# A change to a kernel

A Trainium2 kernel in raw Bass. Each change is traced through the code before it is run; then its result is given, and at the end why.

## The inputs

From the reference program:

~~~python
kernel_name = 'mk_adj_preln_d2_adj_r2_c246d4'
~~~

The reference program's inputs, by name, type and shape:

~~~text
x: float32 [32, 256, 512]
adj: float32 [256, 256]
L0_gnn_W_lang: float32 [512, 512]
L0_gnn_W_grav: float32 [512, 512]
L0_gnn_W_V: float32 [512, 512]
L0_gnn_W_O: float32 [512, 512]
L0_gnn_gate_logit: float32 []
L0_gnn_log_sigma: float32 []
L1_gnn_bias: float32 [512]
~~~

## The kernel

This version passes the check below. Parts that the changes do not touch are left out, as marked.

~~~python
from contextlib import ExitStack
import concourse.bass as bass
from concourse import mybir
F32 = mybir.dt.float32
F32R = mybir.dt.float32r
ALU = mybir.AluOpType
ACT = mybir.ActivationFunctionType
P = 128
LN_EPS = 1e-5
EPS = 1e-8
def adjacency_block(nc, x, adj, w_lang_t, w_grav_t, w_v, w_o_t, gate_logit, log_sigma, bias, out):
    B, N, D = x.shape
    DC = D // P
    NC = N // P
# ... lines 15 to 17 left out
    assert (D, N) == (512, 256) and PAIRS % 2 == 0 and PAIRS >= 4 and DC == C == 4
    x_pairs = x.rearrange("(p g) (k r) d -> p r (g k) d", g=GP, r=P)
    out_pairs = out.rearrange("(p g) (k r) d -> p r (g k) d", g=GP, r=P)
    with ExitStack() as ctx:
        def sb(name, shape, dt=F32):
            return ctx.enter_context(nc.sbuf_tensor(name, shape, dt))
        def hi_lo(name, shape):
            return [sb(name + "_hi", shape, F32R), sb(name + "_lo", shape, F32R)]
        def sem(name):
            return ctx.enter_context(nc.semaphore(name))
        RING = 4
        ring = [ctx.enter_context(nc.psum_tensor(f"ring{j}", [P, 512], F32)) for j in range(RING)]
        gram = [[ctx.enter_context(nc.psum_tensor(f"gram{b}{k}", [P, 2, N], F32)) for k in range(NC)] for b in range(GP)]
        flat = lambda bank: bank[:].rearrange("p k n -> p (k n)")
        k_turned = [gram[b][0] for b in range(GP)]
        L, G = 0, 1
        PLACES = [(name, j) for name in ("yl_lo", "yg_lo", "x1_ready", "v_lo") for j in range(4)]
# ... lines 35 to 37 left out
        assert len(PLACES) % RING == 0
        def place_of(name, j):
            return PLACES.index((name, j))
        ident = sb("ident", [P, P])
# ... lines 42 to 44 left out
        adj_raw = sb("adj_raw", [P, NC, N])
        mask = sb("mask", [P, NC, N])
        adj2 = hi_lo("adj2", [P, NC, N])
        bias_b = sb("bias_b", [P, D])
        scal = sb("scal", [P, 12])
        GATE, LSIG, E_GATE, SIGMA, DEN, W_L, W_G, TWO_S2, INV, NEG_INV = range(10)
        a_form = [hi_lo("a_lang", [P, DC, D]), hi_lo("a_grav", [P, DC, D])]
        w_vo = hi_lo("w_vo", [P, DC, D]) + [sb("w_vo_half", [P, DC, D], F32R)]
        x_in = [sb(f"x_in{i}", [P, C, D]) for i in range(2)]
        x1 = sb("x1", [P, C, D])
        h = sb("h", [P, C, D])
        hT = hi_lo("hT", [P, DC, C * P])
        y = hi_lo("y", [P, 2, DC, C * P])
        v = hi_lo("v", [P, C, D])
        kernels = sb("kernels", [P, 2 * GP, NC * N])
        kl = [kernels[:, b].rearrange("p (k n) -> p k n", k=NC) for b in range(GP)]
        kg = [kernels[:, GP + b].rearrange("p (k n) -> p k n", k=NC) for b in range(GP)]
        q_sb = sb("q_sb", [P, C, 2 * N])
        kT = [hi_lo(f"kT{b}", [P, NC, N]) for b in range(GP)]
        h1s = hi_lo("h1s", [P, C, D])
        sq_mem = nc.dram_tensor("sq_mem", [GP, P, NC], F32).ap()
        rn_mem = nc.dram_tensor("rn_mem", [P, C], F32).ap()
        sq_in = [q_sb[:, 0, b * N:(b + 1) * N] for b in range(GP)]
# ... lines 68 to 70 left out
        unused = adj_raw[:].rearrange("p k n -> p (k n)").bitcast(mybir.dt.bfloat16).rearrange("p (a c n) -> p a c n", a=2, c=C)
# ... lines 72 to 76 left out
        mv0, mv1 = sb("mv0", [P, C, 2]), sb("mv1", [P, C, 2])
        ve0, rs0, nm0 = col("ve0"), col("rs0"), col("nm0")
        ve1, rs1, nm1 = col("ve1"), col("rs1"), col("nm1")
        nrm2, nrm2c, rn, sq = col("nrm2"), col("nrm2c"), col("rn"), col("sq")
        sum_l, sum_g = col("sum_l"), col("sum_g")
        deg_l, degc_l, inv_l, fac_l = col("deg_l"), col("degc_l"), col("inv_l"), col("fac_l")
        degc_g, inv_g, fac_g = col("degc_g"), col("inv_g"), col("fac_g")
        raw = [kernels, x1]
# ... lines 85 to 92 stand in the diff
            c_wv_hi c_wv_lo c_wo_hi c_wo_lo mm_wvo c_vo_hi c_vo_lo c_vo_half
            stat0 var0 rstd0 norm0 h_ready mm_t hT_hi hT_lo
            mm_yl yl_hi yl_lo mm_yg yg_hi yg_lo mm_v v_hi v_lo
            mm_q q_copied mm_s dg_l dg_g nrm_c rn_ready kl_mask kl_sum
            put_sq ld_sq put_rn ld_rn y_lin y_dist kg_exp kg_sum
            col_l col_g kg_scaled k_ready mm_kt kT_hi kT_lo
            mm_o x1_ready stat1 var1 rstd1 norm1 h1_f h1_hi h1_lo x1_bias mm_l out_ready""".split()
        S = {n: sem(n) for n in names}
        KIND = "lg"
        def after(eng, name, per, p, n):
            value = per * p + n
            if isinstance(value, int) and value <= 0:
# ... lines 105 to 109 left out
        def pairs(eng, one_pair, last_pair):
            one_pair(0, 0, first=True)
            later_pairs(eng, one_pair, last_pair)
        def later_pairs(eng, one_pair, last_pair):
            with eng.Fori(0, (PAIRS - 2) // 2) as turn:
                one_pair(2 * turn + 1, 1)
                one_pair(2 * turn + 2, 0)
            last_pair()
# ... lines 118 to 129 stand in the diff
            ("x1_ready", 1): (flat(gram[1][1]), ("y_lin", GP, LAST, 2)),
            ("x1_ready", 2): (flat(gram[0][0]), ("kT_lo", GP, LAST, 1)),
            ("x1_ready", 3): (flat(gram[1][0]), ("kT_lo", GP, LAST, 2)),
            ("out_ready", 0): (ring[1][:], ("v_lo", C, LAST, 2)),
            ("out_ready", 1): (ring_bank("out_ready", 1), ("out_ready", C, LAST, 2)),
            ("out_ready", 2): (flat(gram[0][1]), ("x1_ready", C, LAST, 1)),
            ("out_ready", 3): (flat(gram[1][1]), ("x1_ready", C, LAST, 2)),
        }
        def is_last(q):
            return isinstance(q, int) and q == LAST
# ... lines 140 to 143 left out
        def affine_h1(eng, q, cs=range(C), half=0):
            after(eng, "norm1", 1, q, half + 1)
            standing_alone(eng)
            for c in cs:
                eng.tensor_scalar(h[:, c, :], x1_of(q)[:, c, :], rs1[:, c:c + 1], nm1[:, c:c + 1],
                                  ALU.mult, ALU.add).then_inc(S["h1_f"], 1)
        block = ctx.enter_context(nc.Block())
        @block.sync
        def _(sp):
# ... lines 153 to 170 stand in the diff
                def put_squares(b):
                    after(sp, "dg_g", C, p, NC * (b + 1))
                    sp.dma_start(sq_mem[b], sq[:, NC * b:NC * (b + 1)]).then_inc(S["put_sq"], 16)
                def bring_squares(b):
                    after(sp, "put_sq", 16 * GP, p, 16 * (b + 1))
                    sp.dma_start(sq_in[b], sq_mem[b].rearrange("r k -> (r k)").unsqueeze(0).broadcast_to([P, N])).then_inc(S["ld_sq"], 16)
                put_squares(0)
                bring_squares(0)
                put_squares(1)
                after(sp, "rn_ready", 1, p, 1)
                sp.dma_start(rn_mem, rn[:]).then_inc(S["put_rn"], 16)
                bring_squares(1)
                after(sp, "put_rn", 16, p, 16)
                sp.dma_start(rn_in, rn_mem.rearrange("r c -> (r c)").unsqueeze(0).broadcast_to([P, GP * N])).then_inc(S["ld_rn"], 16)
            def store(q, c):
                after(sp, "out_ready", C, q + 1, c + 1)
                sp.dma_start(out_pairs[q][:, c, :], x1_of(q)[:, c, :]).then_inc(S[f"st_out_{c}"], 16)
            def one_pair(p, par, first=False):
                if not first:
                    for c in range(C):
                        after(sp, "x_moved", C, p - 1, c + 1)
# ... lines 192 to 201 left out
            pairs(sp, one_pair, last_pair)
            for c in range(C):
                sp.wait_ge(S[f"st_out_{c}"], 16 + 16 * PAIRS)
        @block.tensor
        def _(pe):
            def product(dst, lhs, rhs, terms, then=None, passes=((0, 0), (0, 1), (1, 0))):
                for t in range(terms):
                    for a, b in passes:
                        mm = pe.matmul(dst, lhs(a, t), rhs(b, t), start=(t == 0 and (a, b) == passes[0]),
                                       stop=(t == terms - 1 and (a, b) == passes[-1]))
                if then is not None:
                    mm.then_inc(S[then], 1)
            def bank(reader, j, p, prior=None):
                place = place_of(reader, j)
                name, j = PLACES[(place - RING) % len(PLACES)]
# ... lines 217 to 240 stand in the diff
                                          f(a_form[kind][0][:, i, j * P:(j + 1) * P]), ident[:])
                    mm.then_inc(S["mm_low_" + KIND[kind]], 1)
            def turn_h_chunk(p, j):
                if j == 0:
                    after(pe, "h_ready", C, p + 1, C)
                dst = bank("hT_lo", j, p)
                for c in range(C):
                    mm = pe.transpose(dst[:, c * P:(c + 1) * P], h[:, c, j * P:(j + 1) * P], ident[:])
                mm.then_inc(S["mm_t"], 1)
            def project_y(p, kind, js=range(DC)):
                for j in js:
                    name = f"y{KIND[kind]}_lo"
                    dst = bank(name, j, p)
                    if kind == L and j == 0:
                        after(pe, "v_lo", C, p - 1, C)
                    a_hi, a_lo = a_form[kind]
                    for t in range(DC):
                        if kind == L and j == 0:
                            after(pe, "hT_hi", DC, p, t + 1)
                        pe.matmul(dst, a_hi[:, t, j * P:(j + 1) * P], hT[0][:, t, :], start=(t == 0), stop=False)
                    for t in range(j + 1):
                        mm = pe.matmul(dst, a_lo[:, t, j * P:(j + 1) * P], hT[0][:, t, :], start=False, stop=(t == j))
                    mm.then_inc(S[f"mm_y{KIND[kind]}"], 1)
            def project_v(p, js, first):
                for j in js:
                    dst = bank("v_lo", j, p, ("c_vo_lo", 0, 0, DC) if first and j < 3 else None)
                    product(dst, lambda a, t: hT[a][:, t, j * P:(j + 1) * P], lambda b, t: w_vo[b][:, t, :], DC, "mm_v",
                            ((0, 0), (0, 1), (1, 2)))
            def gram_products(p, b):
# ... lines 270 to 273 left out
                at = slice(b * N, (b + 1) * N)
                for k in range(NC):
                    c = NC * b + k
                    product(gram[b][k][:], lambda a, t: hT[a][:, t, c * P:(c + 1) * P], lambda a, t: y[a][:, :, t, at], DC, "mm_q")
            def mirror(p, b):
                after(pe, "q_copied", C, p, NC * (b + 1))
                for k in range(NC):
                    for kind in (G, L):
                        for j in range(NC):
                            at = kind * N + k * P
                            mm = pe.matmul(gram[b][k][:, kind, j * P:(j + 1) * P], q_sb[:, NC * b + j, at:at + P], ident[:],
                                           is_transpose=True, start=False, stop=True, skip_group_check=True)
                mm.then_inc(S["mm_s"], 1)
            def turn_k(q, bs=range(GP)):
                for b in bs:
                    after(pe, "k_ready", GP, q, b + 1)
                    for m in range(NC):
                        for k in range(NC):
                            mm = pe.transpose(k_turned[b][:, m, k * P:(k + 1) * P], kl[b][:, k, m * P:(m + 1) * P], ident[:])
                    mm.then_inc(S["mm_kt"], 1)
            def free_bank(name, j, p):
                if is_last(p) and (name, j) == ("out_ready", 3):
                    return bank(name, j, p, ("v_lo", C, p, 4))
                if is_last(p) and (name, j) == ("out_ready", 1):
                    return bank(name, j, p, ("v_lo", C, p, 1))
                if not is_last(p - 1):
                    return bank(name, j, p)
                dst, read = LAST_BANKS[name, j]
                after(pe, *read)
                return dst
            def attend(p, js=range(C)):
                for j in js:
                    b, k = divmod(j, NC)
                    dst = free_bank("x1_ready", j, p)
                    after(pe, "kT_lo", GP, p - 1, b + 1)
                    after(pe, "v_lo", C, p - 1, NC * (b + 1))
                    product(dst, lambda a, t: kT[b][a][:, t, k * P:(k + 1) * P], lambda a, t: v[a][:, NC * b + t, :], NC, "mm_o")
            def convolve(p, j, passes):
                b, m = divmod(j, NC)
                dst = free_bank("out_ready", j, p)
# ... lines 314 to 333 stand in the diff
                    attend(p)
                gram_products(p, 0)
                if first:
                    pe.wait_ge(S["c_inexact"], 2)
                gram_products(p, 1)
                mirror(p, 0)
                if first:
                    pe.wait_ge(S["c_vo_half"], DC)
# ... lines 342 to 346 left out
                for name, j in TURNS_AND_OUTPUTS:
                    if name == "hT_lo":
                        turn_h_chunk(p, j)
                    elif not first:
                        convolve(p, j, passes)
            def last_pair(passes):
                project_y(LAST, L)
                project_y(LAST, G, (0, 1, 2))
                turn_k(LAST - 1)
                project_y(LAST, G, (3,))
# ... lines 357 to 366 left out
                project_v(LAST, (2, 3), False)
                turn_k(LAST)
                convolve(LAST, 0, passes)
                attend(PAIRS, (0, 1))
                convolve(LAST, 1, passes)
                attend(PAIRS, (2, 3))
                convolve(LAST, 2, passes)
                convolve(LAST, 3, passes)
# ... lines 375 to 385 stand in the diff
                for c in range(C):
                    mm = pe.transpose(GRAMS[j][:, c * P:(c + 1) * P], h[:, c, j * P:(j + 1) * P], ident[:])
                mm.then_inc(S["mm_t"], 1)
            form_low(G)
# ... lines 390 to 396 stand in the diff
            pe.wait_ge(S["c_inexact"], 3)
            flag = pe.value_load(is_inexact[0:1, 0:1])
            with pe.If(flag == 0):
                later(((0, 0), (0, 1)))
            with pe.Else():
                later(((0, 0), (0, 1), (1, 0)))
        @block.scalar
        def _(act):
            def round_hi(dst, src, done):
                act.activation(dst, src, ACT.Copy).then_inc(S[done], 1)
            def split_hi(p, made, place, dst, done, js=range(4)):
                for j in js:
                    after(act, made, 4, p, j + 1)
                    round_hi(dst[:, j, :], ring_bank(place, j), done)
            def split_y(p, kind, js):
                n = KIND[kind]
                split_hi(p, f"mm_y{n}", f"y{n}_lo", y[0][:, kind], f"y{n}_hi", js)
            def halve(p, made, bank, js=range(DC)):
                for j in js:
                    after(act, made, DC, p, j + 1)
                    act.activation(hT[0][:, j, :], bank(j), ACT.Copy, scale=0.5).then_inc(S["hT_hi"], 1)
            def normalise_h(p, par):
                after(act, "norm0", 1, p, 1)
                after(act, "mm_t", DC, p - 1, DC)
                if not (isinstance(p, int) and p < 2):
                    after(act, "h1_lo", C, p - 2, C)
                for c in range(C):
                    act.activation(h[:, c, :], x_in[par][:, c, :], ACT.Relu, bias=nm0[:, c:c + 1],
                                   scale=rs0[:, c:c + 1]).then_inc(S["h_ready"], 1)
            def normalise_h1(q, cs=range(C), half=0):
                after(act, "norm1", 1, q, half + 1)
                if is_last(q):
                    after(act, "mm_l", C, q - 1, cs[-1] + 1)
                for c in cs:
                    h1 = dict(bias=nm1[:, c:c + 1], scale=rs1[:, c:c + 1])
                    act.activation(h1s[0][:, c, :], x1_of(q)[:, c, :], ACT.Relu, **h1).then_inc(S["h1_hi"], 1)
                    if is_last(q) and half == 0:
                        act.activation(h[:, c, :], x1_of(q)[:, c, :], ACT.Relu, **h1).then_inc(S["h1_f"], 1)
            def copy_q(p, cs):
                for c in cs:
# ... lines 437 to 440 left out
                    act.activation(q_sb[:, c, :], GRAMS[c], ACT.Copy).then_inc(S["q_copied"], 1)
            def clamp_distance(q, b):
                after(act, "y_lin", GP, q, b + 1)
                for k in range(NC):
                    c = NC * b + k
                    act.activation(kg[b][:, k, :], kg[b][:, k, :], ACT.Relu, bias=sq[:, c:c + 1]).then_inc(S["y_dist"], 1)
            def gauss(q, b):
                after(act, "y_dist", C, q, NC * (b + 1))
                act.activation(kg[b][:], kg[b][:], ACT.Exp, scale=scal[:, NEG_INV:NEG_INV + 1]).then_inc(S["kg_exp"], 1)
            def scale_g(q, b):
                after(act, "col_g", 3 * GP, q, 3 * (b + 1))
                for k in range(NC):
                    c = NC * b + k
                    act.activation(kg[b][:, k, :], kg[b][:, k, :], ACT.Copy, scale=fac_g[:, c:c + 1]).then_inc(S["kg_scaled"], 1)
            def kernel_hi(q, bs=range(GP)):
# ... lines 456 to 465 stand in the diff
                    round_hi(a_form[kind][0][:, i, i * P:D], GRAMS[i][:, i * P:D], f"a_{KIND[kind]}_hi")
            def form_low(kind):
# ... lines 468 to 492 stand in the diff
                    round_hi(w_vo[0][:, j, :], ring_bank("x1_ready", j), "c_vo_hi")
                    act.activation(w_vo[2][:, j, :], ring_bank("x1_ready", j), ACT.Copy, scale=0.5).then_inc(S["c_vo_half"], 1)
                copy_q(0, range(C))
            def kernel_and_y(p):
                q = p - 1
                split_y(p, L, (0, 1))
                scale_g(q, 0)
                split_y(p, L, (2,))
                scale_g(q, 1)
                split_y(p, L, (3,))
                split_y(p, G, (0, 1, 2))
                kernel_hi(q)
                split_y(p, G, (3,))
# ... lines 506 to 522 left out
            def last_pair():
# ... lines 524 to 538 left out
                for b in range(GP):
                    normalise_h1(LAST, (NC * b, NC * b + 1), half=b)
            pairs(act, one_pair, last_pair)
        @block.vector
        def _(dve):
            def rest_lo(dst, src, hi, done):
                dve.tensor_tensor(dst, src, f(hi), ALU.subtract).then_inc(S[done], 1)
            def split_lo(p, made, place, dst, done, js=range(4)):
                for j in js:
                    after(dve, made, 4, p, j + 1)
                    rest_lo(dst[1][:, j, :], ring_bank(place, j), dst[0][:, j, :], done)
            def split_y(p, kind, js):
                n = KIND[kind]
                for j in js:
                    after(dve, f"y{n}_hi", DC, p, j + 1)
                    rest_lo(y[1][:, kind, j, :], ring_bank(f"y{n}_lo", j), y[0][:, kind, j, :], f"y{n}_lo")
            def twice_rest(p, bank, js=range(DC)):
                for j in js:
                    after(dve, "hT_hi", DC, p, j + 1)
                    dve.scalar_tensor_tensor(out=hT[1][:, j, :], in0=f(hT[0][:, j, :]), scalar=-2.0, in1=bank(j),
                                             op0=ALU.mult, op1=ALU.add).then_inc(S["hT_lo"], 1)
            def statistics(src, st, made, cs):
                for c in cs:
                    dve.bn_stats(st[:, c, :], src[:, c, :]).then_inc(S[made], 1)
            def load_statistics(p, par, cs):
                for c in cs:
                    after(dve, f"ld_x_{c}", 16, p, 16)
                    statistics(x_in[par], st0, "stat0", (c,))
            def mean_variance(p, st, mv, made, var, cs=range(C)):
                after(dve, made, C, p, cs[-1] + 1)
                standing_alone(dve)
                for c in cs:
                    dve.bn_aggr(mv[:, c, :], st[:, c, :]).then_inc(S[var], 1)
            def shift(p, mv, rs, nm, rstd, norm, cs=range(C), half=0):
                after(dve, rstd, 2, p, 2 * half + 2)
                at = slice(cs[0], cs[-1] + 1)
                dve.scalar_tensor_tensor(out=nm[:, at], in0=mv[:, at, 0], scalar=-1.0, in1=rs[:, at],
                                         op0=ALU.mult, op1=ALU.mult).then_inc(S[norm], 1)
            def diagonals(p, b):
                after(dve, "mm_s", GP, p, b + 1)
                for kind, dst, scale, done in ((G, sq, 0.5, "dg_g"), (L, nrm2, 1.0, "dg_l")):
                    for k in range(NC):
                        c = NC * b + k
                        dve.tensor_tensor_reduce(unused[:, kind, c, :], gram[b][k][:, kind, k * P:(k + 1) * P], ident[:], scale, 0.0,
                                                 ALU.mult, ALU.add, dst[:, c:c + 1]).then_inc(S[done], 1)
            by_chunk = lambda row: row.rearrange("p (k r) -> p k r", r=P)
            def mask_cosine(p, b):
                for k in range(NC):
                    ins = dve.scalar_tensor_tensor(out=kl[b][:, k, :], in0=gram[b][k][:, L, :], scalar=0.0, in1=mask[:, k, :],
                                                   op0=ALU.max, op1=ALU.mult)
                ins.then_inc(S["kl_mask"], 1)
            def sum_cosine(p):
                after(dve, "ld_rn", 16, p, 16)
                for c in range(C):
                    b, k = divmod(c, NC)
                    after(dve, "kl_mask", GP, p, b + 1)
                    dve.tensor_tensor_reduce(by_chunk(kl[b][:, k, :]), by_chunk(kl[b][:, k, :]), rn_row[b], 1.0, 0.0,
                                             ALU.mult, ALU.add, sum_l[:, c:c + 1]).then_inc(S["kl_sum"], 1)
            def factor_l(p):
                n = 4
                after(dve, "kl_sum", C, p, C)
                dve.tensor_tensor(deg_l[:], rn[:], sum_l[:], ALU.mult).then_inc(S["col_l"], 1)
# ... lines 601 to 605 left out
                dve.scalar_tensor_tensor(out=fac_l[:], in0=inv_l[:], scalar=scal[:, W_L:W_L + 1], in1=rn[:],
                                         op0=ALU.mult, op1=ALU.mult).then_inc(S["col_l"], 1)
            def distance(q, b):
                after(dve, "ld_sq", 16 * GP, q, 16 * (b + 1))
                for k in range(NC):
                    ins = dve.scalar_tensor_tensor(out=by_chunk(kg[b][:, k, :]), in0=by_chunk(gram[b][k][:, G, :]), scalar=-1.0, in1=sq_row[b],
                                                   op0=ALU.mult, op1=ALU.add)
                ins.then_inc(S["y_lin"], 1)
            def sum_gauss(q, b):
                after(dve, "kg_exp", GP, q, b + 1)
                cs = slice(NC * b, NC * b + NC)
                for k in range(NC):
                    c = NC * b + k
                    dve.tensor_tensor_reduce(kg[b][:, k, :], kg[b][:, k, :], mask[:, k, :], 1.0, 0.0,
                                             ALU.mult, ALU.add, sum_g[:, c:c + 1]).then_inc(S["kg_sum"], 1)
                n = 3 * GP
                after(dve, "kg_sum", C, q, NC * (b + 1))
                dve.tensor_scalar(degc_g[:, cs], sum_g[:, cs], EPS, None, ALU.max).then_inc(S["col_g"], 1)
                after(dve, "col_g", n, q, 3 * b + 1)
                dve.reciprocal(inv_g[:, cs], degc_g[:, cs]).then_inc(S["col_g"], 1)
                after(dve, "col_g", n, q, 3 * b + 2)
                dve.tensor_scalar(fac_g[:, cs], inv_g[:, cs], scal[:, W_G:W_G + 1], None, ALU.mult).then_inc(S["col_g"], 1)
            def mix(q, b):
                after(dve, "col_l", 4, q, 4)
                for k in range(NC):
                    c = NC * b + k
                    after(dve, "kg_scaled", C, q, c + 1)
                    ins = dve.scalar_tensor_tensor(out=kl[b][:, k, :], in0=kl[b][:, k, :], scalar=fac_l[:, c:c + 1],
                                                   in1=kg[b][:, k, :], op0=ALU.mult, op1=ALU.add)
                ins.then_inc(S["k_ready"], 1)
            def kernel_lo(q, bs=range(GP)):
                for b in bs:
                    after(dve, "kT_hi", GP, q, b + 1)
                    rest_lo(kT[b][1][:], k_turned[b][:], kT[b][0][:], "kT_lo")
            def residual(q, cs=range(C)):
                x1 = x1_of(q)
                for c in cs:
                    after(dve, "mm_o", C, q, c + 1)
                    if not is_last(q):
                        after(dve, "x_moved", C, q, c + 1)
                    dve.tensor_tensor(x1[:, c, :], x1[:, c, :], result_bank("x1_ready", c, q), ALU.add).then_inc(S["x1_ready"], 1)
                    after(dve, "x1_ready", C, q, c + 1)
                    statistics(x1, st1, "stat1", (c,))
            def split_h1(q, cs=range(C)):
                for c in cs:
# ... lines 651 to 654 left out
            def finish(q, cs=range(C)):
                x1 = x1_of(q)
                for c in cs:
# ... lines 658 to 660 left out
            def square_adj():
                dve.wait_ge(S["ld_adj"], 16)
                squares = x1[:, 0, :]
                dve.tensor_tensor(squares, adj_raw[:], adj_raw[:], ALU.mult).then_inc(S["c_adj2"], 1)
                dve.wait_ge(S["c_adj2"], 1)
                dve.tensor_copy(adj2[0][:], squares).then_inc(S["c_adj2"], 1)
                dve.wait_ge(S["c_adj2"], 2)
                rest_lo(adj2[1][:], squares, adj2[0][:], "c_adj2")
                dve.wait_ge(S["c_adj2"], 3)
                dve.tensor_scalar(inexact, f(adj2[1][:]).rearrange("p k n -> p (k n)"), 0.0, None, ALU.not_equal).then_inc(S["c_inexact"], 1)
            def scalars():
                s = lambda i: scal[:, i:i + 1]
                dve.wait_ge(S["c_exp"], 2)
                steps = [
                    lambda: dve.tensor_scalar(s(DEN), s(E_GATE), 1.0, None, ALU.add),
                    lambda: dve.reciprocal(s(W_L), s(DEN)),
                    lambda: dve.tensor_scalar(s(W_G), s(W_L), -1.0, 1.0, ALU.mult, ALU.add),
                    lambda: dve.scalar_tensor_tensor(out=s(TWO_S2), in0=s(SIGMA), scalar=2.0, in1=s(SIGMA), op0=ALU.mult, op1=ALU.mult),
                    lambda: dve.reciprocal(s(INV), s(TWO_S2)),
                    lambda: dve.tensor_scalar(s(NEG_INV), s(INV), -1.0, None, ALU.mult),
                ]
# ... lines 682 to 700 stand in the diff
            dve.memset(ones[:], 1.0).then_inc(S["c_ones"], 1)
            dve.memset(neg_half[:], -0.5).then_inc(S["c_ones"], 1)
# ... lines 703 to 730 stand in the diff
                load_statistics(1, 1, range(C))
                mean_variance(1, st0, mv0, "stat0", "var0")
                shift(1, mv0, rs0, nm0, "rstd0", "norm0")
                dve.wait_ge(S["c_mask"], 2)
            def kernel_and_y(p):
                q = p - 1
                split_y(p, L, (0,))
                sum_gauss(q, 0)
                split_y(p, L, (1,))
                sum_gauss(q, 1)
                split_y(p, L, (2, 3))
                mix(q, 0)
                mix(q, 1)
                split_y(p, G, (0, 1, 2))
                kernel_lo(q)
                split_y(p, G, (3,))
            def one_pair(p, par, first=False):
# ... lines 748 to 772 left out
                for name, j in TURNS_AND_OUTPUTS:
                    if name == "hT_lo":
                        twice_rest(p + 1, lambda j: ring_bank("hT_lo", j), (j,))
                    elif not first:
# ... lines 777 to 823 left out
        def _(pool):
            def rstd(p, mv, ve, rs, var, done, cs=range(C), half=0):
                at = slice(cs[0], cs[-1] + 1)
                after(pool, var, C, p, cs[-1] + 1)
                standing_alone(pool)
                pool.tensor_scalar(ve[:, at], mv[:, at, 1], LN_EPS, None, ALU.add).then_inc(S[done], 1)
                after(pool, done, 2, p, 2 * half + 1)
                pool.tensor_tensor(rs[:, at], ve[:, at], neg_half[:, at], ALU.pow).then_inc(S[done], 1)
            def rstd_twice(p):
                after(pool, "var0", C, p, C)
                standing_alone(pool)
                pool.tensor_scalar(ve0[:], mv0[:, :, 1], LN_EPS, 0.25, ALU.add, ALU.mult).then_inc(S["rstd0"], 1)
                after(pool, "rstd0", 2, p, 1)
                pool.tensor_tensor(rs0[:], ve0[:], neg_half[:], ALU.pow).then_inc(S["rstd0"], 1)
            def add_bias(q, cs=range(C)):
                x1 = x1_of(q)
                for c in cs:
                    after(pool, "h1_lo", C, q, c + 1)
                    pool.tensor_tensor(x1[:, c, :], x1[:, c, :], bias_b[:], ALU.add).then_inc(S["x1_bias"], 1)
# ... lines 843 to 849 left out
            def move_x(q, par):
                for c in range(C):
                    after(pool, f"st_out_{c}", 16, q, 16)
                    if c == 0:
                        after(pool, "h_ready", C, q, C)
                    standing_alone(pool)
                    pool.tensor_copy(x1[:, c, :], x_in[par][:, c, :]).then_inc(S["x_moved"], 1)
            pool.memset(ident[:], 0.0).then_inc(S["c_ident"], 1)
            pool.wait_ge(S["c_ident"], 1)
            pool.affine_select(out=ident[:], in_=ident[:], compare_op=ALU.not_equal, fill=1.0, base=0,
# ... lines 860 to 872 stand in the diff
                    move_x(q, 1 - par)
                    rstd(q, mv1, ve1, rs1, "var1", "rstd1")
                rstd_twice(p + 1)
                if not first:
                    affine_h1(pool, q)
                inverse_norms(p)
                if not first:
                    add_bias(q)
            def last_pair():
# ... lines 882 to 887 left out
                rstd(LAST, mv1, ve1, rs1, "var1", "rstd1", (0, 1), half=0)
                add_bias(before, (2, 3))
                rstd(LAST, mv1, ve1, rs1, "var1", "rstd1", (2, 3), half=1)
                add_bias(LAST)
            pairs(pool, one_pair, last_pair)
def kernel(**inputs):
# ... lines 894 to 896 left out
    arrays = {
        "x": inputs["x"],
        "adj": inputs["adj"],
        "w_lang_t": _np.asarray(inputs["L0_gnn_W_lang"]).T,
        "w_grav_t": _np.asarray(inputs["L0_gnn_W_grav"]).T,
# ... lines 902 to 905 left out
        "bias": inputs["L1_gnn_bias"],
# ... lines 907 to 914 left out
~~~

## The check

Each version is built for the chip and then run in the instruction-level simulator with its race detector on. The run must end, and the outputs must be finite and agree with the reference within bounds. A version can fail by a data race, a semaphore race, a deadlock, NaN or inf, wrong values, a read of memory that it has not written, or a refusal by the build. The simulator fills memory that was never written with NaN and refuses most reads of bytes that still belong to an earlier tile.

## Change 1, to the kernel above

~~~diff
--- before.py
+++ after.py
@@ -85,8 +85,8 @@
         raw_v, raw_o = x_in[1], q_sb
         wn = [[y[a][:, kind] for a in range(2)] for kind in range(2)]
         wv_s, wo_s = v, h1s
-        names = """wait_carrier ld_x_0 ld_x_1 ld_x_2 ld_x_3 x_moved ld_adj ld_small ld_l_0 ld_l_1 ld_l_2 ld_l_3
-            ld_g_0 ld_g_1 ld_g_2 ld_g_3 ld_wv ld_wo st_out_0 st_out_1 st_out_2 st_out_3
+        names = """wait_carrier ld_x_0 ld_x_1 ld_x_2 ld_x_3 x_moved ld_adj ld_small ld_l_0 ld_l_1
+            ld_g_0 ld_g_1 ld_bias ld_wv ld_wo st_out_0 st_out_1 st_out_2 st_out_3
             c_inexact mm_inexact c_ident c_ones c_mask c_adj2 c_exp c_col
             mm_wt_l mm_wt_g wn_l_hi wn_l_lo wn_g_hi wn_g_lo mm_a_l mm_a_g a_l_hi a_l_lo a_g_hi a_g_lo
             a_l_twice a_g_twice mm_low_l mm_low_g a_l_low a_g_low
@@ -118,12 +118,13 @@
         def ring_bank(name, j):
             return ring[place_of(name, j) % RING][:]
         GRAMS = [flat(gram[b][k]) for b in range(GP) for k in range(NC)]
-        turned_bank = [GRAMS, [bank[:] for bank in ring]]
+        turned_bank = [bank[:] for bank in ring]
         low_banks = [(ring[0][:], ring[1][:]), (ring[2][:], ring[3][:])]
         def low_place(kind, j):
             if j == 3:
                 return low_banks[kind][0][:, 0:3 * P]
             return low_banks[kind][1][:, (j - 1) * P:(2 * j - 1) * P]
+        WARM = 16
         LAST = PAIRS - 1
         LAST_BANKS = {
             ("x1_ready", 0): (flat(gram[0][1]), ("y_lin", GP, LAST, 1)),
@@ -153,18 +154,17 @@
             def load(p, par, c):
                 sp.dma_start(x_in[par][:, c, :], x_pairs[p][:, c, :]).then_inc(S[f"ld_x_{c}"], 16)
             by_rows = lambda w: w.rearrange("(c r) e -> r c e", r=P)
-            for j in range(DC):
-                e = slice(j * P, (j + 1) * P)
-                sp.dma_start(raw[L][:, :, e], by_rows(w_lang_t)[:, :, e]).then_inc(S[f"ld_l_{j}"], 16)
-            for j in range(DC):
-                e = slice(j * P, (j + 1) * P)
-                sp.dma_start(raw[G][:, :, e], by_rows(w_grav_t)[:, :, e]).then_inc(S[f"ld_g_{j}"], 16)
+            for kind, w in ((L, w_lang_t), (G, w_grav_t)):
+                for half in range(2):
+                    e = slice(half * N, (half + 1) * N)
+                    sp.dma_start(raw[kind][:, :, e], by_rows(w)[:, :, e]).then_inc(S[f"ld_{KIND[kind]}_{half}"], 16)
             for c in range(C):
                 load(0, 0, c)
+            sp.dma_start(adj_raw[:], by_rows(adj)).then_inc(S["ld_adj"], 16)
             sp.dma_start(raw_v[:], by_rows(w_v)).then_inc(S["ld_wv"], 16)
             sp.dma_start(raw_o[:], by_rows(w_o_t)).then_inc(S["ld_wo"], 16)
-            sp.dma_start(adj_raw[:], by_rows(adj)).then_inc(S["ld_adj"], 16)
-            sp.wait_ge(S["c_wv_lo"], 1)
+            sp.dma_start(bias_b[:], bias.unsqueeze(0).broadcast_to([P, D])).then_inc(S["ld_bias"], 16)
+            sp.wait_ge(S["c_wv_lo"], DC)
             for c in range(C):
                 load(1, 1, c)
             def spread_rows(p):
@@ -217,24 +217,30 @@
                 ahead = {"hT_lo": 1, "x1_ready": -1}.get(name, 0)
                 if prior is not None:
                     after(pe, *prior)
-                else:
+                elif place >= RING or not isinstance(p, int) or p > 0:
                     after(pe, name, 4, p + ahead - (place < RING), j + 1)
                 return ring[place % RING][:]
-            def turn_weights(kind):
-                for j in range(DC):
-                    pe.wait_ge(S[f"ld_{KIND[kind]}_{j}"], 16)
-                    for c in range(DC):
-                        mm = pe.transpose(turned_bank[kind][j][:, c * P:(c + 1) * P], raw[kind][:, c, j * P:(j + 1) * P], ident[:])
-                    mm.then_inc(S["mm_wt_" + KIND[kind]], 1)
-            def form_rows(kind):
-                pe.wait_ge(S[f"wn_{KIND[kind]}_lo"], DC)
+            def turn_weights(kind, j):
+                pe.wait_ge(S[f"ld_{KIND[kind]}_{j // 2}"], 16)
+                if kind == G:
+                    pe.wait_ge(S["wn_l_lo"], j + 1)
+                for c in range(DC):
+                    mm = pe.transpose(turned_bank[j][:, c * P:(c + 1) * P], raw[kind][:, c, j * P:(j + 1) * P], ident[:])
+                mm.then_inc(S["mm_wt_" + KIND[kind]], 1)
+            def form_rows(kind, t):
+                pe.wait_ge(S[f"wn_{KIND[kind]}_lo"], t + 1)
+                passes = ((0, 0), (0, 1), (1, 0))
                 for i in range(DC):
-                    if kind == G:
+                    if kind == G and t == 0:
                         pe.wait_ge(S["a_l_lo"], i + 1)
-                    product(GRAMS[i][:, i * P:D], lambda a, t: wn[kind][a][:, t, i * P:(i + 1) * P],
-                            lambda a, t: wn[kind][a][:, t, i * P:D], DC, "mm_a_" + KIND[kind])
+                    for a, b in passes:
+                        mm = pe.matmul(GRAMS[i][:, i * P:D], wn[kind][a][:, t, i * P:(i + 1) * P], wn[kind][b][:, t, i * P:D],
+                                       start=(t == 0 and (a, b) == passes[0]), stop=(t == DC - 1 and (a, b) == passes[-1]))
+                    if t == DC - 1:
+                        mm.then_inc(S["mm_a_" + KIND[kind]], 1)
             def form_low(kind):
                 pe.wait_ge(S[f"a_{KIND[kind]}_hi"], DC)
+                pe.wait_ge(S["wn_g_lo"], 4 if kind == G else 2)
                 for j in range(1, DC):
                     for i in range(j):
                         mm = pe.transpose(low_place(kind, j)[:, i * P:(i + 1) * P],
@@ -314,20 +320,23 @@
                 after(pe, "h1_lo", C, p - 1, NC * (b + 1))
                 product(dst, lambda a, t: adj2[a][:, t, m * P:(m + 1) * P], lambda a, t: h1s[a][:, NC * b + t, :], NC, "mm_l", passes)
             def one_pair(p, par, first=False, passes=None):
-                project_y(p, L)
                 if first:
+                    project_y(p, L, (0, 1))
+                    pe.wait_ge(S["a_g_low"], DC - 1)
+                    project_y(p, L, (2, 3))
+                    pe.wait_ge(S["a_g_lo"], DC)
+                    pe.wait_ge(S["a_g_twice"], DC - 1)
+                    project_y(p, G)
                     pe.wait_ge(S["c_inexact"], 1)
                     pe.wait_ge(S["hT_lo"], DC)
                     pe.matmul(GRAMS[3], ones_r[:], inexact, start=True, stop=True).then_inc(S["mm_inexact"], 1)
-                    pe.wait_ge(S["a_g_lo"], DC)
-                    pe.wait_ge(S["a_g_twice"], DC - 1)
-                    project_y(p, G)
-                    pe.wait_ge(S["c_wv_lo"], 1)
-                    pe.wait_ge(S["c_wo_lo"], 1)
+                    pe.wait_ge(S["c_wv_lo"], DC)
+                    pe.wait_ge(S["c_wo_lo"], DC)
                     for j in range(DC):
                         dst = bank("x1_ready", j, p, ("c_vo_lo", 0, 0, 1) if j == 3 else None)
                         product(dst, lambda a, t: wv_s[a][:, t, j * P:(j + 1) * P], lambda b, t: wo_s[b][:, t, :], DC, "mm_wvo")
                 else:
+                    project_y(p, L)
                     project_y(p, G, (0, 1, 2))
                     turn_k(p - 1)
                     project_y(p, G, (3,))
@@ -375,11 +384,24 @@
                 for j in range(C):
                     convolve(PAIRS, j, passes)
             pe.wait_ge(S["c_ident"], 2)
-            turn_weights(L)
-            turn_weights(G)
-            form_rows(L)
-            form_rows(G)
+            for _ in range(WARM):
+                pe.transpose(turned_bank[3][:, 0:P], ident[:], ident[:])
+            turn_weights(L, 0)
+            turn_weights(L, 1)
+            form_rows(L, 0)
+            turn_weights(L, 2)
+            turn_weights(L, 3)
+            form_rows(L, 1)
+            form_rows(L, 2)
+            turn_weights(G, 0)
+            form_rows(L, 3)
+            for j in range(1, DC):
+                turn_weights(G, j)
+            form_rows(G, 0)
+            form_rows(G, 1)
             form_low(L)
+            form_rows(G, 2)
+            form_rows(G, 3)
             for j in range(DC):
                 pe.wait_ge(S["h_ready"], C)
                 pe.wait_ge(S["a_g_lo"], j + 1)
@@ -390,7 +412,6 @@
             pe.wait_ge(S["c_ones"], 3)
             pe.wait_ge(S["a_l_twice"], DC - 1)
             pe.wait_ge(S["a_l_low"], DC - 1)
-            pe.wait_ge(S["a_g_low"], DC - 1)
             one_pair(0, 0, first=True)
             def later(passes):
                 later_pairs(pe, lambda p, par: one_pair(p, par, passes=passes), lambda: last_pair(passes))
@@ -456,10 +477,14 @@
                 for b in bs:
                     after(act, "mm_kt", GP, q, b + 1)
                     round_hi(kT[b][0][:], k_turned[b][:], "kT_hi")
-            def turned_weights_hi(kind):
-                for j in range(DC):
+            def turned_weights_hi(kind, js=range(DC)):
+                for j in js:
                     act.wait_ge(S["mm_wt_" + KIND[kind]], j + 1)
-                    round_hi(wn[kind][0][:, j, :], turned_bank[kind][j], f"wn_{KIND[kind]}_hi")
+                    round_hi(wn[kind][0][:, j, :], turned_bank[j], f"wn_{KIND[kind]}_hi")
+            def raw_hi(dst, src, loaded, done, cs=range(DC)):
+                act.wait_ge(S[loaded], 16)
+                for c in cs:
+                    round_hi(dst[0][:, c, :], src[:, c, :], done)
             def form_hi(kind, rows_of_a):
                 for i in rows_of_a:
                     act.wait_ge(S["mm_a_" + KIND[kind]], i + 1)
@@ -468,25 +493,26 @@
                 for j in range(1, DC):
                     act.wait_ge(S["mm_low_" + KIND[kind]], max(j, 2))
                     round_hi(a_form[kind][0][:, j, 0:j * P], low_place(kind, j), f"a_{KIND[kind]}_low")
+            act.wait_ge(S["ld_small"], 32)
+            act.activation(scal[:, E_GATE:E_GATE + 1], scal[:, GATE:GATE + 1], ACT.Exp, scale=-1.0).then_inc(S["c_exp"], 1)
+            act.activation(scal[:, SIGMA:SIGMA + 1], scal[:, LSIG:LSIG + 1], ACT.Exp).then_inc(S["c_exp"], 1)
             turned_weights_hi(L)
-            turned_weights_hi(G)
-            form_hi(L, range(DC))
-            form_hi(G, (0, 1))
+            turned_weights_hi(G, (0,))
+            form_hi(L, (0, 1))
+            turned_weights_hi(G, (1,))
+            form_hi(L, (2, 3))
+            turned_weights_hi(G, (2, 3))
             normalise_h(0, 0)
-            form_hi(G, (2, 3))
+            raw_hi(wv_s, raw_v, "ld_wv", "c_wv_hi", (0, 1))
             form_low(L)
+            raw_hi(wv_s, raw_v, "ld_wv", "c_wv_hi", (2, 3))
+            form_hi(G, range(DC))
             halve(0, "mm_t", lambda j: GRAMS[j])
             form_low(G)
-            act.wait_ge(S["ld_small"], 48)
-            act.activation(scal[:, E_GATE:E_GATE + 1], scal[:, GATE:GATE + 1], ACT.Exp, scale=-1.0).then_inc(S["c_exp"], 1)
-            act.activation(scal[:, SIGMA:SIGMA + 1], scal[:, LSIG:LSIG + 1], ACT.Exp).then_inc(S["c_exp"], 1)
             def first_pair():
-                split_y(0, L, (0, 1))
-                act.wait_ge(S["ld_wv"], 16)
-                round_hi(wv_s[0][:], raw_v[:], "c_wv_hi")
-                split_y(0, L, (2, 3))
-                act.wait_ge(S["ld_wo"], 16)
-                round_hi(wo_s[0][:], raw_o[:], "c_wo_hi")
+                for j in range(DC):
+                    split_y(0, L, (j,))
+                    raw_hi(wo_s, raw_o, "ld_wo", "c_wo_hi", (j,))
                 split_y(0, G, range(DC))
                 for j in range(DC):
                     act.wait_ge(S["mm_wvo"], j + 1)
@@ -682,19 +708,24 @@
                 for n, step in enumerate(steps):
                     step().then_inc(S["c_col"], 1)
                     dve.wait_ge(S["c_col"], n + 1)
-            def turned_weights_lo(kind):
-                for j in range(DC):
+            def turned_weights_lo(kind, js=range(DC)):
+                for j in js:
                     dve.wait_ge(S[f"wn_{KIND[kind]}_hi"], j + 1)
-                    rest_lo(wn[kind][1][:, j, :], turned_bank[kind][j], wn[kind][0][:, j, :], f"wn_{KIND[kind]}_lo")
-            def form_lo(kind):
-                n = KIND[kind]
-                for i in range(DC):
-                    dve.wait_ge(S[f"a_{n}_hi"], i + 1)
-                    rest_lo(a_form[kind][1][:, i, i * P:D], GRAMS[i][:, i * P:D], a_form[kind][0][:, i, i * P:D], f"a_{n}_lo")
+                    rest_lo(wn[kind][1][:, j, :], turned_bank[j], wn[kind][0][:, j, :], f"wn_{KIND[kind]}_lo")
+            def raw_lo(dst, src, made, done, cs=range(DC)):
+                for c in cs:
+                    dve.wait_ge(S[made], c + 1)
+                    rest_lo(dst[1][:, c, :], src[:, c, :], dst[0][:, c, :], done)
+            def form_lo(kind, rows_of_a):
+                for i in rows_of_a:
+                    dve.wait_ge(S[f"a_{KIND[kind]}_hi"], i + 1)
+                    rest_lo(a_form[kind][1][:, i, i * P:D], GRAMS[i][:, i * P:D], a_form[kind][0][:, i, i * P:D],
+                            f"a_{KIND[kind]}_lo")
+            def form_twice(kind):
                 for i in range(DC - 1):
-                    dve.wait_ge(S[f"a_{n}_lo"], i + 1)
+                    dve.wait_ge(S[f"a_{KIND[kind]}_lo"], i + 1)
                     right = a_form[kind][1][:, i, (i + 1) * P:D]
-                    dve.tensor_scalar(right, f(right), 2.0, None, ALU.mult).then_inc(S[f"a_{n}_twice"], 1)
+                    dve.tensor_scalar(right, f(right), 2.0, None, ALU.mult).then_inc(S[f"a_{KIND[kind]}_twice"], 1)
             dve.sem_inc(S["out_ready"], C)
             for c in range(C):
                 dve.sem_inc(S[f"st_out_{c}"], 16)
@@ -703,28 +734,32 @@
             dve.wait_ge(S["c_ones"], 1)
             dve.tensor_copy(ones_r[:], ones[:]).then_inc(S["c_ones"], 1)
             turned_weights_lo(L)
-            turned_weights_lo(G)
+            turned_weights_lo(G, (0,))
+            form_lo(L, (0, 1))
+            turned_weights_lo(G, (1,))
+            form_lo(L, (2, 3))
+            turned_weights_lo(G, (2, 3))
             load_statistics(0, 0, range(C))
             mean_variance(0, st0, mv0, "stat0", "var0")
+            form_twice(L)
+            square_adj()
             shift(0, mv0, rs0, nm0, "rstd0", "norm0")
-            form_lo(L)
-            form_lo(G)
-            twice_rest(0, lambda j: GRAMS[j])
+            scalars()
+            raw_lo(wv_s, raw_v, "c_wv_hi", "c_wv_lo")
+            form_lo(G, range(DC))
+            form_twice(G)
             def first_pair():
-                square_adj()
-                split_y(0, L, (0, 1))
-                dve.wait_ge(S["c_wv_hi"], 1)
-                rest_lo(wv_s[1][:], raw_v[:], wv_s[0][:], "c_wv_lo")
-                split_y(0, L, (2, 3))
-                scalars()
+                for j in range(DC):
+                    split_y(0, L, (j,))
+                    raw_lo(wo_s, raw_o, "c_wo_hi", "c_wo_lo", (j,))
+                for j in range(DC):
+                    split_y(0, G, (j,))
+                    twice_rest(0, lambda j: GRAMS[j], (j,))
                 dve.wait_ge(S["mm_inexact"], 1)
                 dve.tensor_reduce(most_inexact[:], GRAMS[3][0:1], mybir.AxisListType.X,
                                   ALU.max).then_inc(S["c_inexact"], 1)
                 dve.wait_ge(S["c_inexact"], 2)
                 dve.tensor_copy(is_inexact[:], most_inexact[:]).then_inc(S["c_inexact"], 1)
-                dve.wait_ge(S["c_wo_hi"], 1)
-                rest_lo(wo_s[1][:], raw_o[:], wo_s[0][:], "c_wo_lo")
-                split_y(0, G, range(DC))
                 for j in range(DC):
                     dve.wait_ge(S["c_vo_half"], j + 1)
                     rest_lo(w_vo[1][:, j, :], ring_bank("x1_ready", j), w_vo[0][:, j, :], "c_vo_lo")
@@ -860,13 +895,13 @@
                                pattern=[[-1, P]], channel_multiplier=1).then_inc(S["c_ident"], 1)
             pool.dma_start(scal[:, GATE:GATE + 1], gate_logit.to_broadcast([P, 1])).then_inc(S["ld_small"], 16)
             pool.dma_start(scal[:, LSIG:LSIG + 1], log_sigma.to_broadcast([P, 1])).then_inc(S["ld_small"], 16)
-            pool.dma_start(bias_b[:], bias.unsqueeze(0).broadcast_to([P, D])).then_inc(S["ld_small"], 16)
             pool.wait_ge(S["c_ones"], 2)
             rstd_twice(0)
             pool.wait_ge(S["ld_adj"], 16)
             for k in range(NC):
                 pool.affine_select(out=mask[:, k, :], in_=adj_raw[:, k, :], compare_op=ALU.not_equal, fill=0.0,
                                    base=k * P, pattern=[[-1, N]], channel_multiplier=1).then_inc(S["c_mask"], 1)
+            pool.wait_ge(S["ld_bias"], 16)
             def one_pair(p, par, first=False):
                 q = p - 1
                 if not first:
~~~

### Trace

1. The hunks in order.
- Names: `ld_l_2/3` and `ld_g_2/3` go; `ld_bias` comes.
- `turned_bank` becomes the four ring banks for both kinds; `WARM = 16`.
- SP: weights in halves, `adj` earlier, `bias_b` loaded by SP, `c_wv_lo` wait now `DC`.
- PE helpers: `bank` skips its wait for `p == 0` and `place < RING`; `turn_weights` and `form_rows` take one chunk; `form_low` gains a `wn_g_lo` wait.
- PE first pair: `a_g_low` moves in, `project_y(G)` precedes the inexact matmul, `c_wv_lo`/`c_wo_lo` waits become `DC`.
- PE prologue: warm transposes and interleaving.
- ACT: `raw_hi`, new order, `ld_small` 32, exponentials first.
- DVE: `raw_lo`, `form_twice`; `square_adj` and `scalars` earlier, `twice_rest(0)` later.
- Pool: bias DMA removed, `ld_bias` wait added.

2. Weight loads. `half` 0 covers columns 0:256 and half 1 covers 256:512. `turn_weights` waits `ld_*_{j // 2}`, so j=0,1 take half 0 and j=2,3 half 1. Each semaphore gets one DMA of 16. Closed.

3. Ring reuse. Warm transposes write ring 3 after `c_ident` 2; L chunk 3 later overwrites it on PE, whose matmuls complete in program order by the Trainium skill's TensorE page. Nobody reads the warm data. Can G chunk j overwrite L chunk j too soon? `pe.wait_ge(S["wn_l_lo"], j + 1)` follows DVE's read, itself after ACT's `wn_l_hi`. For j=0, 1, 3 the values are 1, 2, 4. Both readers have left the bank.

4. Accumulation. `form_rows(L, 0)` opens a group in each `GRAMS[i]` with `start` only on pass (0,0); t=1,2,3 add, and t=3 stops. Could one start clear another open group? The skill's PSUM page makes the cleared zone the whole 2 KiB bank by quadrant. Each i has its own bank, and interleaved transposes go to ring banks. Each bank gets 12 matmuls and one start. Chunk t is read after `wn_*_lo >= t + 1`, and `wn[kind][1][:, j, :]` is its index. For G, t=0 waits `a_l_lo >= i + 1`, covering ACT and DVE reads of the bank.

5. `form_low`. L writes rings 0 and 1, which last held G chunks 0 and 1; `wn_g_lo >= 2` frees them. G writes rings 2 and 3 after `wn_g_lo >= 4`. ACT's `max(j, 2)` holds its first ring 1 read until both groups for that bank are in. The upper hi blocks are ready by `a_*_hi >= DC`. Holds.

6. Prologue progress, a deadlock search. PE runs L0, L1, rows L0, L2, L3, rows L1, L2, G0, rows L3. ACT and DVE process L 0..3 then G 0, so G0 does not depend on form results. `form_hi(L, (0, 1))` waits `mm_a_l` from rows L3, which needs only `wn_l_lo` 4. PE then turns G1..G3; ACT and DVE take G1, L rows 2,3, G2, G3 in matching order. PE rows G0 and G1 need `a_l_lo` 4 and `wn_g_lo` 2, all reachable.

7. DVE next does statistics, `form_twice(L)`, `square_adj`, `shift`. Pool supplies `rstd0` after `c_ones` 2 and `var0`; neither needs `ld_adj`. ACT waits `norm0` in `normalise_h(0, 0)`, produced before `scalars`. `scalars` needs `c_exp` 2, which ACT issued first after `ld_small` 32, exactly two Pool DMAs. DVE `raw_lo` for chunks 2,3 needs ACT past `form_low(L)`; PE reaches that after rows G1. DVE then makes `a_g_lo`, ACT having made `a_g_hi`; PE transposes h into `GRAMS[j]` after `a_g_lo >= j + 1`. No cycle.

8. `square_adj` now writes `x1[:, 0, :]`, and `raw[G]` is `x1`. Is PE still reading it? DVE has passed `turned_weights_lo(G, (2, 3))`, hence `wn_g_hi` 4, hence `mm_wt_g` 4. All PE reads are complete. Later `move_x` waits `h_ready`, which follows `norm0`, which follows `square_adj`. The alias of `inexact` is in left-out lines and cannot be checked; no printed line shows a collision.

9. Wv: `v` and `x_in[1]`. ACT raises `c_wv_hi` 4 times and DVE `c_wv_lo` 4 times; SP waits 4 before reloading `x_in[1]`. Could the second `ld_x_c` increment meet the first wait for 16? DVE's `load_statistics(0, ...)` precedes `raw_lo`, so that wait has passed. Wo: four chunks into `h1s`; PE waits `c_wo_lo` 4, and `copy_q` overwrites `q_sb` only after the `mm_wvo` waits.

10. Skipped bank wait. For p=0, `yl_lo` 0 and 1 use rings 0 and 1, and `a_l_low >= 3` was waited before `one_pair`. Rings 2 and 3 follow `a_g_low >= 3`. Every low read is complete, so the skip loses no protection. Keeping a wait on `hT_lo` there would have clashed with the late `twice_rest`. Later passes, with p>0 or a register p, still wait.

11. y aliases `wn`. `split_y(0, L)` writes after `mm_yl`, and G after `mm_yg`; both come after all PE `form_rows`. `project_y` reads `a_lo` and the low blocks: L after `a_l_twice` 3 and `a_l_low` 3, G after `a_g_lo` 4, `a_g_twice` 3 and the `a_g_low` wait above it.

12. Late `twice_rest`. `project_y` uses only `hT[0]`, so it can precede `hT_lo`. DVE alternates `split_y(0, G, (j,))` and `twice_rest`. PE finishes `project_y(G)` first, freed by `yl_lo`, then waits `hT_lo >= 4` before overwriting `GRAMS[3]`. The gram products follow that wait, so `hT[1]` is written and `twice_rest` has released all four banks; `gram_products(p, 1)` also waits `c_inexact` 2, after DVE's read of the inexact product in `GRAMS[3]`. DVE waits `mm_inexact` only after these, then produces `c_inexact` 2 and 3. PE's j=3 wait for `c_vo_lo` 1 is met afterwards. No cycle and no premature read.

13. Bias: SP's DMA counts on `ld_bias`, Pool waits 16 before any `add_bias`. Pool is the printed reader. The body of `finish` is left out; a read there would be ordered if it waits on `x1_bias`, which cannot be confirmed. The operands stay legal: ACT and DVE read PSUM, and their outputs are SBUF.

14. Weighing. The riskiest access is `project_y(0, L)` writing the ring with its normal wait skipped, closed by `a_l_low` and `a_g_low`. Next is the early write of `x1`, closed through `mm_wt_g`. What remains is the unseen alias of `inexact`. The printed lines show no fault, so the forecast is a pass.

Verdict before the run: it passes the check (chance of passing: 87 in 100).

### Result

The version passed the check.

## Why change 1 passed

A near version deadlocked:

~~~text
DeadlockException: Deadlock detected!
simulate(): machine quiescent with 45 timeline(s) still parked — deadlock:
  core 0 I-2843: parked on SemWait { wait: SyncWait { sync_type: semaphore, id: 149, ant_name: Some("mm_wvo"), wait_mode: sem_ge_imm, wait_value: Some(4), wait_reg: None }, receive_overhead_ns: 8 }
  core 0 I-3328: parked on SemWait { wait: SyncWait { sync_type: semaphore, id: 120, ant_name: Some("mm_inexact"), wait_mode: sem_ge_imm, wait_value: Some(1), wait_reg: None }, receive_overhead_ns: 7 }
[cut]
~~~

From that version to this one:

~~~diff
--- before.py
+++ after.py
@@ -328,4 +328,7 @@
                     pe.wait_ge(S["a_g_twice"], DC - 1)
                     project_y(p, G)
+                    pe.wait_ge(S["c_inexact"], 1)
+                    pe.wait_ge(S["hT_lo"], DC)
+                    pe.matmul(GRAMS[3], ones_r[:], inexact, start=True, stop=True).then_inc(S["mm_inexact"], 1)
                     pe.wait_ge(S["c_wv_lo"], DC)
                     pe.wait_ge(S["c_wo_lo"], DC)
@@ -333,7 +336,4 @@
                         dst = bank("x1_ready", j, p, ("c_vo_lo", 0, 0, 1) if j == 3 else None)
                         product(dst, lambda a, t: wv_s[a][:, t, j * P:(j + 1) * P], lambda b, t: wo_s[b][:, t, :], DC, "mm_wvo")
-                    pe.wait_ge(S["c_inexact"], 1)
-                    pe.wait_ge(S["hT_lo"], DC)
-                    pe.matmul(GRAMS[3], ones_r[:], inexact, start=True, stop=True).then_inc(S["mm_inexact"], 1)
                 else:
                     project_y(p, L)
~~~

The place most easily broken is PE's first pair, where a three-engine order meets. DVE runs all `twice_rest(0, ...)`, then `dve.wait_ge(S["mm_inexact"], 1)`, and only later writes `c_vo_lo`. PE's fourth weight product waits `("c_vo_lo", 0, 0, 1) if j == 3`.

In this version PE issues `pe.matmul(GRAMS[3], ones_r[:], inexact, ...)` before the four products. Its waits `c_inexact` 1 and `hT_lo` 4 come from DVE work that precedes DVE's wait. So `mm_inexact` arrives, DVE moves on, ACT rounds chunk 0 after `mm_wvo` 1, DVE raises `c_vo_lo`, and PE may form chunk 3.

The near version put the inexact matmul after those products. PE then needed `c_vo_lo` 1 for j=3, DVE needed `mm_inexact` 1 before producing it, and PE would issue that matmul only after j=3. The message shows the two waits `mm_inexact` 1 and `mm_wvo` 4. The latter is ACT's, starved by the same stop. PE's own park on `c_vo_lo` is likely in the cut part.

The rule comes from the code: an in-order stream cannot issue an instruction behind a wait which that instruction must release. Elsewhere, `a_l_low`, `a_g_low`, `wn_l_lo` and `wn_g_lo` guard the reused ring banks.

The trace in hindsight. The forecast was right. Step 12 decided it: it traced `hT_lo` 4, then `mm_inexact`, then `c_vo_lo` 1, which is the exact chain the near version closes into a cycle. The counts hold: 12 matmuls per bank in step 4, four increments each of `c_wv_lo` and `c_wo_lo`, two `ld_small` DMAs for 32.

Step 10's remark on a clashing `hT_lo` wait rests on the left-out tail of `PLACES`. Steps 8 and 13 named doubts in left-out lines, the alias of `inexact` and the body of `finish`; the pass shows no fault from either under the simulator's check, but says nothing of a chip, which was not run.

To carry over. When a change reorders prologue work across PE, ACT and DVE, list for each wait the producing instruction and every wait issued before it on the producer's own engine, including conditional ones such as the `j == 3` bank wait, and look for a return to the start.
